# A change to a kernel

A Trainium2 kernel in raw Bass. Each change is traced through the code before it is run; then its result is given, and at the end why.

## The inputs

The reference program's inputs, by name, type and shape:

~~~text
x: float32 [3125, 256]
src: int32 [53125]
dst: int32 [53125]
L0_gnn_W: float32 [256, 256]
L0_gnn_b: float32 [256]
L0_gnn_alpha: float32 [1]
L0_mix_w_qkv: float32 [256, 768]
L0_mix_b_qkv: float32 [768]
L0_mix_kln_g: float32 [32]
L0_mix_kln_b: float32 [32]
L0_mix_vln_g: float32 [32]
L0_mix_vln_b: float32 [32]
L0_mix_w1: float32 [256, 256]
L0_mix_b1: float32 [256]
L0_mix_w2: float32 [256, 256]
L0_mix_b2: float32 [256]
L0_ffn_Wr: float32 [256, 8]
L0_ffn_br: float32 [8]
L0_ffn_W1: float32 [8, 256, 256]
L0_ffn_b1: float32 [8, 256]
L0_ffn_g1: float32 [8, 256]
L0_ffn_be1: float32 [8, 256]
L0_ffn_m1: float32 [8, 256]
L0_ffn_v1: float32 [8, 256]
L0_ffn_W2: float32 [8, 256, 256]
L0_ffn_b2: float32 [8, 256]
L0_ffn_g2: float32 [8, 256]
L0_ffn_be2: float32 [8, 256]
L0_ffn_m2: float32 [8, 256]
L0_ffn_v2: float32 [8, 256]
L0_ffn_Wo: float32 [8, 256, 256]
L0_ffn_bo: float32 [8, 256]
~~~

## The kernel

This version passes the check below. Parts that the changes do not touch are left out, as marked.

~~~python
import numpy as np
import concourse.bass as bass
from concourse import mybir
from contextlib import ExitStack
N, D, E = 3125, 256, 53125
P = 112
NT = 28
NP = P * NT
TG = 4
NG = NT // TG
GN = TG * P
LAST = N - (NT - 1) * P
EXP = 8
# ... lines 14 to 20 left out
KV_PEEL, KV_BODY, KV_LOOP = 4, 8, 2
KV_REST = KV_PEEL + KV_BODY * KV_LOOP
# ... lines 23 to 29 stand in the diff
LN_EPS, BN_EPS = 1e-5, 1e-3
O_WT, O_KV, O_W1, O_W2, O_WR, O_WQ = 0, 256, 768, 1024, 1280, 1288
# ... lines 32 to 35 left out
def build(nc, x_d, edges_d, wffn_d, bn_d, wsm_d, col_d, row_d, bo_d, out_d):
# ... lines 37 to 40 left out
    ds = bass.ds
    table_d = nc.dram_tensor("table_d", [NP, 2 * D], f16).ap()
    base_d = nc.dram_tensor("base_d", [NP, D], f32).ap()
# ... lines 44 to 49 stand in the diff
            return where.enter_context(nc.sbuf_tensor(name, shape, dt))
        def sem(name):
            return ctx.enter_context(nc.semaphore(name))
# ... lines 53 to 58 left out
        ident = sb("ident", [128, 128], f32)
# ... lines 60 to 63 left out
        wrs = sb("wrs", [128, 2, 2, EXP], f32r)
# ... lines 65 to 71 stand in the diff
        epsc = sb("epsc", [128, 1], f32)
# ... lines 73 to 78 left out
        pro = ExitStack()
# ... lines 80 to 110 left out
        fb_e = sb("fb_e", [EP, 2], i32, pro)
        fb_g = sb("fb_g", [EP, 2 * D], f16, pro)
        fb_o = sb("fb_o", [EP, P], f16, pro)
        fb_d = sb("fb_d", [EP, 1], f32, pro)
# ... lines 115 to 120 stand in the diff
        t2 = sb("t2", [128, 2, GN], f32)
        x2T = sb("x2T", [128, 2, 2, GN], f32r)
# ... lines 123 to 129 stand in the diff
        bst2 = sb("bst2", [P, 6], f32)
# ... lines 131 to 135 left out
        lg = sb("lg", [P, TG, EXP], f32)
# ... lines 137 to 144 stand in the diff
        wlo = sb("wlo", [128, EXP, 3, 2, D], f32r)
        t1 = sb("t1", [128, 2, GN], f32)
        h1 = sb("h1", [128, 2, 2, GN], f32r)
        h2 = sb("h2", [128, 2, 2, GN], f32r)
        B = [ctx.enter_context(nc.psum_tensor(f"bank{i}", [128, 512], f32)) for i in range(8)]
        TRP = [B[0], B[1]]
# ... lines 151 to 157 stand in the diff
        ML = B[7][:P, D + 2 * P:D + 2 * P + TG * EXP]
        S = {n: sem(n) for n in (
            "edges_in nxt_in x_in0 x_in1 x_in2 x_in3 wsm_in col_in row_in bn_in bo_in w_in0 w_in1 w_in2 w_in3 w_in4 w_in5 w_in6 w_in7 "
# ... lines 161 to 177 stand in the diff
        def settle(eng):
            eng.sem_inc(S["settled"], 1)
        def bc_out(ap, n):
            return ap.rearrange("p (o m) -> p o m", o=1).to_broadcast([ap.shape[0], n, ap.shape[1]])
        def bc_in(ap, m):
            return ap.rearrange("p (n o) -> p n o", o=1).to_broadcast([ap.shape[0], ap.shape[1], m])
        A_AT, X_AT, W_AT = (None, 0, 1, 2), (3, 4, 5, 6), 8
        NORM_AT = {2: 0, 3: 1, 5: 2}
        MP_BEFORE = (1, 2, 3, 4, 4, 4, 4, 4, 4)
        def alone(q):
            return isinstance(q, int) and q == 0
        def mt_of(q, t):
            return B[t % 2][:, 0:2 * P] if alone(q) else MT
        def mp_of(q, t):
# ... lines 192 to 197 stand in the diff
        def _(sp):
# ... lines 199 to 205 left out
            sp.dma_start(T["rowv"][:, :], row_d.to_broadcast([128, RW])).then_inc(S["row_in"], 16)
# ... lines 207 to 220 stand in the diff
            sp.dma_start(T["cnt_t"][:, :], cnt_d.rearrange("(t p) -> t p", p=P)).then_inc(S["cnt_in"], 16)
            ef = edges_d.rearrange("e two -> (e two)")
            sp.wait_ge(S["starts_sb"], 1)
            with sp.Fori(0, NT) as t:
                v = sp.value_load(starts[0:1, ds(t, 1)], min_val=0, max_val=E - WIN)
                sp.dma_start(win[:, ds(t, 1), :, :].rearrange("p o s two -> p o (s two)"),
                             ef[ds(v * 2, 2 * WIN)].rearrange("(p o k) -> p o k", p=128, o=1))\
                    .then_inc(S["win_in"], 16)
                sp.wait_ge(S["win_in"], (t + 1) * 16)
                settle(sp)
            def load_base(t, k):
                settle(sp)
                sp.dma_start(bs[:, k, 0, :], base_d[ds(t * P, P), :]).then_inc(S[f"bs_in{k}"], 16)
                sp.dma_start(bs[:, k, 1, :], self_d[ds(t * P, P), :]).then_inc(S[f"bs_in{k}"], 16)
            def load_xg(q):
                settle(sp)
                sp.dma_start(xg[:, :, :, :, :].rearrange("p t h c n -> p t (h c n)").bitcast(f32),
                             xnT_d[ds(q * TG, TG), :, :].rearrange("t p n -> p t n")).then_inc(S["xg_in"], 16)
            sp.sem_inc(S["out_sent"], 1)
            sp.wait_ge(S["base_out"], 64)
            sp.wait_ge(S["own_out"], 64)
            sp.wait_ge(S["fb_over"], 1)
            for k in range(XT):
                sp.wait_ge(S[f"xT_out{k}"], 16 * (NT // XT))
# ... lines 245 to 271 stand in the diff
            def link(ins):
# ... lines 273 to 279 stand in the diff
                          allow_small_or_imprecise_dtypes=True).then_inc(S["consts"], 1)
            pool.iota(tbase[:, :], [[P, NT]], base=0, channel_multiplier=0,
                      allow_small_or_imprecise_dtypes=True).then_inc(S["consts"], 1)
            pool.iota(iotaP[:, :], [[1, P]], base=0, channel_multiplier=0,
                      allow_small_or_imprecise_dtypes=True).then_inc(S["consts"], 1)
            link(pool.memset(ident[:, :], 0.0))
            pool.affine_select(out=ident[:, :], in_=ident[:, :], compare_op=ALU.not_equal, fill=1.0, base=0,
                               pattern=[[-1, 128]], channel_multiplier=1).then_inc(S["consts"], 1)
            link(pool.memset(T["ltri"][:, :], 1.0))
            pool.affine_select(out=T["ltri"][:, :], in_=T["ltri"][:, :], compare_op=ALU.is_gt, fill=0.0, base=0,
                               pattern=[[1, NT]], channel_multiplier=-1).then_inc(S["consts"], 1)
            pool.memset(T["ones"][:, :], 1.0).then_inc(S["consts"], 1)
            pool.memset(T["vsum"][:, :], 0.0).then_inc(S["consts"], 1)
            pool.memset(T["kvn"][:, :, :], 1.0).then_inc(S["consts"], 1)
# ... lines 294 to 296 left out
            pool.memset(fb_z[:, :], 0.0).then_inc(S["consts"], 1)
            pool.memset(T["kvs"][:, :, :], 0.0).then_inc(S["consts"], 1)
            pool.iota(posn[:, :], [[1, EC]], base=0, channel_multiplier=EC,
                      allow_small_or_imprecise_dtypes=True).then_inc(S["consts"], 1)
# ... lines 301 to 321 left out
                pool.tensor_copy(idx[:, k:k + 1, :], win[:, ds(t, 1), :, 0]).then_inc(S["idx_ready"], 1)
# ... lines 323 to 361 left out
            pool.sem_inc(S["fb_over"], 1)
            with pool.Fori(TG // 2, NT // 2 - 1) as i:
                tile_gathers(i * 2, 0)
                tile_gathers(i * 2 + 1, 1)
            tile_gathers(NT - 2, 0)
# ... lines 367 to 373 stand in the diff
                               bias=epsc[:P, :]).then_inc(S["ln_std"], 1)
                act.wait_ge(S["ln_ready"], i + 1)
                with act.Fori(7 * i, 7 * i + 7) as t:
                    act.activation(xn[:, ds(t, 1), :], x_all[:, ds(t, 1), :], ACT.Identity,
                                   bias=T["nmr"][:, ds(t, 1)], scale=T["rstd"][:, ds(t, 1)])\
                        .then_inc(S["xn_ready"], 1)
            act.wait_ge(S["xn_ready"], NT)
            act.wait_ge(S["bsc_ready"], 2)
# ... lines 382 to 387 stand in the diff
            act.activation(T["cnt_ab"][:, :], CNT[:CA, 0:CB], ACT.Copy).then_inc(S["cnt_sb"], 1)
            act.wait_ge(S["wkv_ready"], 2)
            act.activation(wkv[:, 0, :, :], wsm[:, :, O_KV:O_KV + 512], ACT.Copy).then_inc(S["wrest_hi"], 1)
            act.activation(T["sq"][0:33, :].bitcast(f32r), T["bkv"][:, :], ACT.Copy).then_inc(S["wrest_hi"], 1)
            act.activation(bkvs[0:32, :], T["bkv"][0:32, :], ACT.Copy).then_inc(S["wrest_hi"], 1)
            act.activation(onesr[:, :], T["one33"][:, :], ACT.Copy).then_inc(S["wrest_hi"], 1)
            act.wait_ge(S["deg_sb"], 1)
            act.activation(T["deg"][:, :], T["deg"][:, :], ACT.Sqrt).then_inc(S["deg_sqrt"], 1)
            def table_high(n, slot, used):
# ... lines 397 to 401 left out
                ins.then_inc(S["xs_hi"], 1)
# ... lines 403 to 405 left out
            def kv_copy(t, k):
                after(act, "tr_ps", t - 1)
                act.activation(T["xc"][:, k % 2:k % 2 + 1, :], xn[:, ds(t, 1), :], ACT.Copy).then_inc(S["xc_ready"], 1)
# ... lines 409 to 457 left out
            for c in range(2):
                act.activation(wms[:, 0, c, :], KVP[c][:, 0:D], ACT.Copy).then_inc(S["wm_hi"], 1)
            act.sem_inc(S["pro_over"], 1)
# ... lines 461 to 464 left out
            def weights_high(e):
                act.wait_ge(S[f"w_in{e}"], 16)
                act.activation(whi[:, e, :, :, :], wst[:, :, :, :] if e == 0 else wraw[:, e, :, :, :],
                               ACT.Copy).then_inc(S["w_hi"], 1)
            act.sem_inc(S["l1_act"], 1)
            act.sem_inc(S["l2_act"], 1)
            def expert_relu(l, g, e, after_mlp=False):
# ... lines 472 to 476 left out
                for c in range(2):
                    act.wait_ge(S[name + "_ps"], m * 2 + (c + 1))
                    act.activation(buf[:, c, :], banks[c][:, 0:GN], ACT.Relu, bias=bnbi[:, l, e, c:c + 1],
                                   scale=bnsc[:, l, e, c:c + 1]).then_inc(S[name + "_act"], 1)
# ... lines 481 to 489 stand in the diff
                for c in range(2):
                    act.wait_ge(S["g_ps"], q * 2 + (c + 1))
                    act.activation(t2[:, c, :], H2P[c][:, 0:GN], ACT.Gelu, bias=cm[:, c:c + 1]).then_inc(S["g_act"], 1)
                act.wait_ge(S["g_act"], q * 2 + 2)
                after(act, "mp_ps", q * 8 - 4)
                act.activation(gT[:, 0, :, :], t2[:, :, :], ACT.Copy).then_inc(S["g_hi"], 1)
            def agg_high(q, t):
                after(act, "mp_ps", q * 8 + t if t else q * 8 - 4)
                act.wait_ge(S["mt_ps"], (mt_count(q, A_AT[t]) if t else a0_count(q)) + 1)
                act.activation(aT[:, 0, :, :], mt_of(q, t).rearrange("p (c n) -> p c n", c=2), ACT.Copy)\
                    .then_inc(S["mt_hi"], 1)
            def x2_high(q, t):
                after(act, "l1_ps", q * 16)
                act.wait_ge(S["mt_ps"], mt_count(q, X_AT[t]) + 1)
                act.activation(x2T[:, 0, :, t * P:t * P + P], mt_of(q, t).rearrange("p (c n) -> p c n", c=2), ACT.Copy)\
                    .then_inc(S["mt_hi"], 1)
            def deviation(q, t):
                act.wait_ge(S["var_ready"], q * TG + (t + 1))
                act.activation(sd2[:, t:t + 1], mv2[:, t, 1:2], ACT.Sqrt, bias=epsc[:P, :]).then_inc(S["std_ready"], 1)
            def norm(q, t):
                act.wait_ge(S["nmr_ready"], q * TG + (t + 1))
                act.activation(xn2[:, t, :], x1[:, t, :], ACT.Identity, bias=nm2[:, t:t + 1],
                               scale=rs2[:, t:t + 1]).then_inc(S["xn2_ready"], 1)
# ... lines 513 to 518 stand in the diff
            load_weights(2)
# ... lines 520 to 539 left out
            softmax(0)
# ... lines 541 to 546 stand in the diff
                expert_relu(0, g, 1)
                expert_relu(1, g, 0, prepare)
                expert_high(0, g, 1)
                expert_high(1, g, 0)
                for e in range(1, EXP - 1):
                    if prepare and e in (1, 3, 5):
                        agg_low(q * TG + (e // 2 + 1))
                    expert_relu(0, g, e + 1)
                    if prepare and e == 6:
                        deviation(q, 3)
                    expert_relu(1, g, e)
                    if prepare and e in NORM_AT:
                        norm(q, NORM_AT[e])
                    if prepare and e == 6:
                        x2_high(q, 0)
                    expert_high(0, g, e + 1)
                    if prepare and e == 6:
                        x2_high(q, 1)
                    expert_high(1, g, e)
                    if prepare:
                        if e in (1, 2, 4):
                            deviation(q, e // 2)
                        if e in (1, 3, 5):
                            agg_high(q, e // 2 + 1)
                if prepare:
                    norm(q, 3)
                    x2_high(q, 2)
                if ahead:
                    agg_low(q * TG + TG)
                expert_relu(1, g, EXP - 1)
                if prepare:
                    x2_high(q, 3)
                expert_high(1, g, EXP - 1)
                if prepare:
# ... lines 581 to 590 stand in the diff
            def link(ins):
# ... lines 592 to 602 left out
            def row_scales(i):
# ... lines 604 to 606 left out
                dve.scalar_tensor_tensor(out=T["nmr"][:, w], in0=T["mv"][:, w, 0], scalar=-1.0, in1=T["rstd"][:, w],
                                         op0=ALU.mult, op1=ALU.mult).then_inc(S["ln_ready"], 1)
            def one_hots(c, k):
                after(dve, "one_free", c - 1)
                dve.tensor_tensor(oneA[:, k, :, :], iotaA[:, :, :],
                                  ab_f[:, 0, ds(c * CH, CH)].rearrange("p (o m) -> p o m", o=1)
                                  .to_broadcast([EP, CA, CH]), ALU.is_equal).then_inc(S["one_ready"], 1)
                dve.tensor_tensor(oneB[:, k, :, :], iotaB[:, :, :],
                                  ab_f[:, 1, ds(c * CH, CH)].rearrange("p (o m) -> p o m", o=1)
                                  .to_broadcast([EP, CB, CH]), ALU.is_equal).then_inc(S["one_ready"], 1)
# ... lines 617 to 625 left out
            link(dve.memset(viol[:, :], 0.0))
# ... lines 627 to 633 stand in the diff
            dve.tensor_tensor(viol[:, 0:EC - 1], edg[:, 0:EC - 1, 1], edg[:, 1:EC, 1], ALU.is_gt)
# ... lines 635 to 640 left out
            dve.wait_ge(S["consts"], CONSTS)
# ... lines 642 to 647 left out
            dve.tensor_scalar(T["bntmp"][:, :, :, :], bnv[:, :, 4, :, :], BN_EPS, None, ALU.add).then_inc(S["bn_v"], 1)
# ... lines 649 to 653 left out
            link(dve.tensor_tensor(bnsc[:, :, :, :], T["bntmp"][:, :, :, :], bnv[:, :, 1, :, :], ALU.mult))
            link(dve.tensor_tensor(T["bntmp"][:, :, :, :], bnv[:, :, 0, :, :], bnv[:, :, 3, :, :], ALU.subtract))
# ... lines 656 to 661 stand in the diff
                link(dve.reduce_sum(T["gm"][:, c, :], wv, axis=AX))
                link(dve.tensor_scalar(T["gm"][:, c, :], T["gm"][:, c, :], -1.0 / HC, None, ALU.mult))
                ins = dve.tensor_tensor(wv, wv, bc_in(T["gm"][:, c, :], HC), ALU.add)
# ... lines 665 to 671 left out
            dve.tensor_tensor(T["bkv"][:, :].rearrange("p (h d) -> p h d", d=HC), brow_v, bc_in(T["gb"][:, :], HC),
                              ALU.add).then_inc(S["wkv_ready"], 1)
# ... lines 674 to 851 left out
            dve.sem_inc(S["l1_lo"], 1)
            dve.sem_inc(S["l2_lo"], 1)
# ... lines 854 to 866 left out
            def agg_own(q, t, src):
                if t == 0:
                    after(dve, "mt_ps", mt_count(q - 1, A_AT[3]) + 1)
                else:
                    dve.wait_ge(S["mt_ps"], (mt_count(q, A_AT[t - 1]) if t > 1 else a0_count(q)) + 1)
                dve.wait_ge(S[f"bs_in{t % 2}"], q * 64 + (t // 2 * 32 + 32))
                dve.wait_ge(S["agg_evac"], q * TG + (t + 2))
                dve.scalar_tensor_tensor(out=ag2[:, :], in0=bs[:, t % 2, 1, :], scalar=ro[:, ds(q * TG + t, 1)],
                                         in1=src, op0=ALU.mult, op1=ALU.add).then_inc(S["ag_ready"], 1)
# ... lines 876 to 879 left out
            def agg_cut(q, t):
                dve.wait_ge(S["mt_hi"], q * 8 + (t + 1))
                dve.tensor_tensor(aT[:, 1, :, :], mt_of(q, t).rearrange("p (c n) -> p c n", c=2),
                                  aT[:, 0, :, :].bitcast(f32), ALU.subtract).then_inc(S["mt_lo"], 1)
            def x2_cut(q, t):
                w = slice(t * P, t * P + P)
                dve.wait_ge(S["mt_hi"], q * 8 + (t + 5))
                dve.tensor_tensor(x2T[:, 1, :, w], mt_of(q, t).rearrange("p (c n) -> p c n", c=2),
                                  x2T[:, 0, :, w].bitcast(f32), ALU.subtract).then_inc(S["mt_lo"], 1)
            def residual(q, t):
                dve.wait_ge(S["mp_ps"], q * 8 + (t + 1))
                dve.tensor_tensor(x1[:, t, :], mp_of(q, t), bs[:, t % 2, 0, :], ALU.add).then_inc(S["mp_free"], 1)
                dve.wait_ge(S["mp_free"], q * 8 + (t + 1))
                dve.bn_stats(bst2[:, :], x1[:, t, :]).then_inc(S["st_ready"], 1)
                dve.wait_ge(S["st_ready"], q * TG + (t + 1))
                settle(dve)
                dve.bn_aggr(mv2[:, t, :], bst2[:, :]).then_inc(S["var_ready"], 1)
            def scales(q, t):
# ... lines 898 to 900 left out
                dve.scalar_tensor_tensor(out=nm2[:, t:t + 1], in0=mv2[:, t, 0:1], scalar=-1.0, in1=rs2[:, t:t + 1],
                                         op0=ALU.mult, op1=ALU.mult).then_inc(S["nmr_ready"], 1)
            def softmax(q):
# ... lines 904 to 912 left out
                dve.reduce_sum(sm[:, :], lg2[:, :, :], axis=AX).then_inc(S["r_sum"], 1)
                dve.wait_ge(S["r_sum"], q * 2 + 1)
# ... lines 915 to 942 stand in the diff
            mlp(0)
# ... lines 944 to 962 left out
            weights_low(6)
# ... lines 964 to 983 stand in the diff
                        one_hot(q * TG + TG, e - 5)
                    if prepare and e in NORM_AT:
# ... lines 986 to 1007 stand in the diff
                    agg_add(q + 1, 0)
# ... lines 1009 to 1026 stand in the diff
                pe.wait_ge(S["one_ready"], c * 2 + 2)
                for j in range(CH):
                    ins = pe.matmul(CNT[:CA, 0:CB], oneA[:, k, :, j], oneB[:, k, :, j],
                                    start=first and j == 0, stop=last and j == CH - 1, skip_group_check=True)
# ... lines 1031 to 1038 left out
            pe.sem_inc(S["cnt_ps"], 1)
            ones = T["ones"]
            pe.wait_ge(S["consts"], CONSTS)
            pe.wait_ge(S["cnt_in"], 16)
            pe.transpose(CNT[:P, 128:128 + NT], T["cnt_t"][:, :], ident[:NT, :NT]).then_inc(S["cntT_ps"], 1)
# ... lines 1044 to 1078 left out
            def kv_turn(t, k):
# ... lines 1080 to 1084 left out
                if not const or t >= 3:
                    last = const and t - 3 == NT - 1
# ... lines 1087 to 1137 left out
            ins.then_inc(S["wm_ps"], 1)
# ... lines 1139 to 1149 stand in the diff
                    pe.wait_ge(S["mt_lo"], mt_count(g, X_AT[3]) + 1)
                pe.wait_ge(S["w_lo"], e + 1)
                after(pe, "l1_act", m * 2)
                for c in range(2):
# ... lines 1154 to 1158 left out
                    ins.then_inc(S["l1_ps"], 1)
            def layer2(g, e, after_mlp=False):
# ... lines 1161 to 1164 left out
                pe.wait_ge(S["l1_hi"], m + 1)
# ... lines 1166 to 1171 left out
                for c in range(2):
                    w = slice(128 * c, 128 * c + 128)
                    for k in range(2):
                        ins = pe.matmul(H2P[c][:, 0:GN], whi[:, e, 1, k, w], h1[:, 1, k, :], start=False, stop=k == 1)
                    ins.then_inc(S["l2_ps"], 1)
            def layer3(g, e):
# ... lines 1178 to 1192 stand in the diff
                for c in range(2):
                    w = slice(128 * c, 128 * c + 128)
                    for k in range(2):
                        pe.matmul(H2P[c][:, 0:GN], wms[:, 0, k, w], xg[:, :, 0, k, :], start=k == 0, stop=False)
                        pe.matmul(H2P[c][:, 0:GN], wms[:, 0, k, w], xg[:, :, 1, k, :], start=False, stop=False)
                        ins = pe.matmul(H2P[c][:, 0:GN], wms[:, 1, k, w], xg[:, :, 0, k, :], start=False, stop=k == 1)
                    ins.then_inc(S["g_ps"], 1)
            def small_bank(mt, mp):
                after(pe, "mt_lo", mt)
                after(pe, "mp_free", mp)
# ... lines 1203 to 1223 left out
            def project(q, t):
# ... lines 1225 to 1231 left out
                for i, (lhs, at, wts) in enumerate(((gT, w, w2s), (aT, slice(0, P), wgT))):
                    if i and alone(q):
                        pe.wait_ge(S["mt_lo"], t + 1)
# ... lines 1235 to 1238 left out
                ins.then_inc(S["mp_ps"], 1)
# ... lines 1240 to 1248 left out
                ins.then_inc(S["r_ps"], 1)
# ... lines 1250 to 1260 stand in the diff
            for t in range(TG):
# ... lines 1262 to 1268 left out
            layer1(0, 0)
# ... lines 1270 to 1294 stand in the diff
                    if prepare and e in (1, 2, 4):
                        project(q, e // 2)
                    if prepare and e == 6:
                        x2_transpose(q, 0)
                    layer3(g, e - 1)
                    if prepare and e in (1, 3, 5):
                        agg_transpose(q, e // 2 + 1)
                    if prepare and e == 6:
                        x2_transpose(q, 1)
                if ahead:
                    agg(q * TG + TG, 1)
                if prepare:
                    x2_transpose(q, 2)
                layer2(g, EXP - 1)
                if prepare:
                    x2_transpose(q, 3)
                layer3(g, EXP - 2)
                if prepare:
# ... lines 1313 to 1322 stand in the diff
    a = {k: np.asarray(v) for k, v in inputs.items()}
# ... lines 1324 to 1346 left out
~~~

## The check

Each version is built for the chip and then run in the instruction-level simulator with its race detector on. The run must end, and the outputs must be finite and agree with the reference within bounds. A version can fail by a data race, a semaphore race, a deadlock, NaN or inf, wrong values, a read of memory that it has not written, or a refusal by the build. The simulator fills memory that was never written with NaN and refuses most reads of bytes that still belong to an earlier tile. The race detector takes semaphore waits and drains, with what follows from them, as order. Queue order serves between TensorE's matmuls and transposes, except in the row-tile case below; on another engine it does not order a compute instruction's write after an earlier compute instruction's read, whatever the distance. It also counts as data races, when nothing orders them, two engines on one PSUM bank and 32-partition quadrant, reads included; two matmuls from different row tiles of one tiling mode into one bank and quadrant; and two Pool instructions in which different Q7 cores both read or both write the same 16 partitions, the cores being counted from each operand's start partition. A wait on an engine's compute instruction covers its earlier compute instructions. Most reads of SBUF or PSUM bytes last written under another tensor's name are refused, padding included.

## Change 1, to the kernel above

~~~diff
--- before.py
+++ after.py
@@ -23,7 +23,7 @@
 UNIT_TURNS = (2, 6)
 XT = 4
 TB_SLOTS = 7
-CONSTS = 16
+CONSTS = 15
 WS = WIN // 128
 US = 8
 SCALE = 2048.0
@@ -44,6 +44,7 @@
     self_d = nc.dram_tensor("self_d", [NP, D], f32).ap()
     xnT_d = nc.dram_tensor("xnT_d", [NT, 128, 4 * P], f32).ap()
     cnt_d = nc.dram_tensor("cnt_d", [NP], f32).ap()
+    wt_d = nc.dram_tensor("wt_d", [3, EXP * TG, P], f32).ap()
     ctx = ExitStack()
     with ctx:
         def sb(name, shape, dt, where=ctx):
@@ -65,7 +66,7 @@
         bnsc = sb("bnsc", [128, 2, EXP, 2], f32)
         bnbi = sb("bnbi", [128, 2, EXP, 2], f32)
         cm = sb("cm", [128, 2], f32)
-        bo4 = sb("bo4", [32, TG, D], f32)
+        bos = sb("bos", [3 * EXP, D], f32r)
         rd = sb("rd", [P, NT], f32)
         ro = sb("ro", [P, NT], f32)
         br_b = sb("br_b", [P, EXP], f32)
@@ -115,6 +116,8 @@
         fb_w = sb("fb_w", [EP, 3, NT], f32, pro)
         fb_z = sb("fb_z", [EP, 512], f16, pro)
         wst = sb("wst", [128, 3, 2, D], f32, pro)
+        bo_f = sb("bo_f", [EXP, D], f32, pro)
+        bo_h = sb("bo_h", [EXP, 2, D], f32r, pro)
         pro.close()
         xg = sb("xg", [128, TG, 2, 2, P], f32r)
         bs = sb("bs", [P, 2, 2, D], f32)
@@ -123,7 +126,8 @@
         gT = sb("gT", [128, 2, 2, GN], f32r)
         x1 = sb("x1", [P, TG, D], f32)
         xb = ags
-        acc = sb("acc", [P, TG, D], f32)
+        ysb = sb("ysb", [128, 2, GN], f32)
+        wb = sb("wb", [128, 2, GN], f32)
         ag1 = sb("ag1", [P, D], f32)
         ag2 = sb("ag2", [P, D], f32)
         aT = sb("aT", [128, 2, 2, P], f32r)
@@ -137,8 +141,8 @@
         lg2 = sb("lg2", [P, TG, EXP], f32)
         mx = sb("mx", [P, TG], f32)
         sm = sb("sm", [P, TG], f32)
-        wn = sb("wn", [P, TG, EXP], f32)
-        wT = sb("wT", [TG * EXP, P], f32)
+        wn = sb("wn", [P, EXP, TG], f32)
+        wT = sb("wT", [EXP * TG, 3, P], f32)
         whi = sb("whi", [128, EXP, 3, 2, D], f32r)
         with ExitStack() as raw:
             wraw = sb("wraw", [128, EXP, 3, 2, D], f32, raw)
@@ -151,7 +155,7 @@
         KVP = [B[2], B[3]]
         KA, KS, CNT, MSC = B[4], B[5], B[6], B[7]
         H1P, H2P = [B[0], B[1]], [B[2], B[3]]
-        YP = [B[4][:P, 0:D], B[4][:P, D:2 * D], B[5][:P, 0:D], B[5][:P, D:2 * D]]
+        YP = [B[4], B[5]]
         AGG = B[6]
         MP = B[7][:P, 0:D]
         MT = B[7][:, D:D + 2 * P]
@@ -161,17 +165,18 @@
             "settled consts pool_link dve_link dve_loop_link "
             "base_mul bsc_ready ln_var ln_std ln_ready xn_ready one_ready one_free cnt_ps cnt_sb cnt_out cnt_in tot_sb cntT_ps "
             "start_ps starts_sb stf_sb flag_ps flag_sb deg_sb deg_sqrt dinv_sb base_out "
-            "xs_hi tb_ready tb_out0 tb_out1 tb_out2 tb_out3 tb_out4 tb_out5 tb_out6 own_out win_in idx_ready "
+            "xs_hi tb_ready tb_out0 tb_out1 tb_out2 tb_out3 tb_out4 tb_out5 tb_out6 own_out win_in idx_ready bo_hi bo_lo "
             "wkv_ready wrest_hi wrest_lo w_hi w_lo bn_v bn_sd bn_ready rT_ps rT_sb wm_ps wm_hi wm_lo pro_over "
             "xc_ready tr_ps xT_hi xT_lo xT_out0 xT_out1 xT_out2 xT_out3 kv_ps sq_ready s2_ready sd_ready kn_ready v_added kv_sum kvs_sb "
             "fb_zero fb_link fb_wt fb_idx fb_gath fb_oh fb_mm fb_sum fb_res fb_scaled fb_add fb_over "
             "gath0 gath1 dl_ready unit_done oh_ready agg_evac alo_ready ag_ready "
             "mt_ps mt_hi mt_lo mp_ps mp_free st_ready var_ready std_ready rs_ready nmr_ready xn2_ready "
             "g_ps g_act g_hi g_lo r_ps r_lg r_max r_sub r_exp r_sum w_ready xg_in bs_in0 bs_in1 "
-            "l1_ps l1_act l1_hi l1_lo l2_ps l2_act l2_hi l2_lo y_ps y_used out_sent"
+            "l1_ps l1_act l1_hi l1_lo l2_ps l2_act l2_mul l2_hi l2_lo "
+            "wt_hi wt_out wb_in0 wb_in1 wr_in wr_used l3_done y_evac held out_sent"
         ).split()}
         block = ctx.enter_context(nc.Block())
-        FROM_ONE = ("l1_act", "l1_lo", "l2_act", "l2_lo", "y_ps", "out_sent")
+        FROM_ONE = ("l1_act", "l1_lo", "l2_act", "l2_lo", "out_sent")
         def after(eng, name, value):
             if not isinstance(value, int) or value > 0:
                 eng.wait_ge(S[name], value + 1 if name in FROM_ONE else value)
@@ -192,6 +197,10 @@
             return B[5][:P, 0:D] if alone(q) and t % 2 else MP
         def mt_count(q, at):
             return q * 9 + (1 + at)
+        def out_count(g):
+            return (g + 1) * 8 + (0 if isinstance(g, int) and g == NG - 1 else 4)
+        def out_of(g, t):
+            return B[t][:P, 0:D] if isinstance(g, int) and g == NG - 1 else MP
         def a0_count(q):
             return 0 if alone(q) else q * 9 - 1
         @block.sync
@@ -207,14 +216,16 @@
             sp.dma_start(T["bn"][:, :, :, :, :], bn_d).then_inc(S["bn_in"], 16)
             sp.dma_start(T["col"][:, :], col_d).then_inc(S["col_in"], 16)
             sp.dma_start(wsm[:, :, :], wsm_d).then_inc(S["wsm_in"], 16)
-            sp.wait_ge(S["consts"], 1)
-            for t in range(TG):
-                sp.dma_start(bo4[EXP * t:EXP * t + EXP, t, :], bo_d).then_inc(S["bo_in"], 16)
+            sp.dma_start(bo_f[:, :], bo_d).then_inc(S["bo_in"], 16)
             sp.dma_start(wst[:, :, :, :], wffn_d[:, 0, :, :, :]).then_inc(S["w_in0"], 16)
             for i in range(4):
                 sp.wait_ge(S["xn_ready"], 7 * i + 7)
                 sp.dma_start(self_d.rearrange("(t p) d -> p t d", p=P)[:, 7 * i:7 * i + 7, :],
                              xn[:, 7 * i:7 * i + 7, :]).then_inc(S["own_out"], 16)
+            sp.wait_ge(S["bo_hi"], 1)
+            sp.wait_ge(S["bo_lo"], 1)
+            for r, part in enumerate((0, 0, 1)):
+                sp.dma_start(bos[EXP * r:EXP * r + EXP, :], bo_h[:, part, :]).then_inc(S["bo_in"], 16)
             sp.wait_ge(S["cnt_sb"], 1)
             sp.dma_start(cnt_d.rearrange("(a b) -> a b", b=CB), T["cnt_ab"][:, :]).then_inc(S["cnt_out"], 16)
             sp.wait_ge(S["cnt_out"], 16)
@@ -245,27 +256,62 @@
             load_xg(0)
             for t in range(2):
                 load_base(t, t % 2)
-            def group_loads(q, tiles):
-                for t in range(tiles):
-                    sp.wait_ge(S["mp_free"], q * 8 + (t + 1))
-                    load_base(q * TG + (t + 2), t % 2)
+            ov = out_d.rearrange("(g t p) d -> g p t d", t=TG, p=P)
+            def store(g):
+                sp.wait_ge(S["mp_free"], out_count(g) + TG)
+                settle(sp)
+                sp.dma_start(ov[ds(g, 1)].rearrange("g p t d -> p (g t) d"), xb[:, :, :]).then_inc(S["out_sent"], 16)
+            def send_weights(g, last):
+                after(sp, "l2_mul", g * EXP)
+                after(sp, "wr_used", g)
+                sp.wait_ge(S["mt_lo"], mt_count(g, W_AT - last) + 1)
+                settle(sp)
+                sp.dma_start(wt_d.rearrange("k r n -> r k n"), wT[:, :, :]).then_inc(S["wt_out"], 16)
+                sp.wait_ge(S["wt_out"], g * 16 + 16)
+            def load_weight(g, e):
+                settle(sp)
+                sp.dma_start(wb[:, e % 2, :],
+                             wt_d[0:1, TG * e:TG * e + TG, :].rearrange("k t n -> k (t n)").to_broadcast([128, GN]))\
+                    .then_inc(S[f"wb_in{e % 2}"], 16)
+            def load_rows(g):
+                rows = wt_d.rearrange("k (e t) n -> (k e) (t n)", t=TG)
+                sp.dma_start(wb[0:2 * EXP, 1, :], rows[EXP:3 * EXP, :]).then_inc(S["wr_in"], 16)
+                sp.dma_start(wb[2 * EXP:3 * EXP, 1, :], rows[EXP:2 * EXP, :]).then_inc(S["wr_in"], 16)
+            def next_base(q, t):
+                sp.wait_ge(S["mp_free"], q * 8 + (t + 1))
+                load_base(q * TG + (t + 2), t % 2)
+            def group(g, prepare, ahead):
+                q, last = g + 1, int(not prepare)
+                send_weights(g, last)
+                load_weight(g, 0)
+                load_rows(g)
+                if ahead:
+                    sp.wait_ge(S["g_ps"], g * 2 + 4)
+                    load_xg(g + 2)
+                if not isinstance(g, int) or g:
+                    store(g - 1)
+                sp.wait_ge(S["wr_used"], g + 1)
+                load_weight(g, 1)
+                for e in range(EXP - 2):
+                    if prepare and e in (1, 2, 4) and (ahead or e < 4):
+                        next_base(q, e // 2)
+                    sp.wait_ge(S["l2_mul"], g * EXP + (e + 1))
+                    load_weight(g, e + 2)
+                if ahead:
+                    next_base(q, 3)
             sp.wait_ge(S["g_ps"], 2)
             load_xg(1)
-            group_loads(0, TG)
-            ov = out_d.rearrange("(g t p) d -> g p t d", t=TG, p=P)
-            def store(g):
-                sp.wait_ge(S["y_used"], (g + 1) * (EXP * TG))
-                settle(sp)
-                sp.dma_start(ov[ds(g, 1)].rearrange("g p t d -> p (g t) d"), acc[:, :, :]).then_inc(S["out_sent"], 16)
-            with sp.Fori(0, NG - 2) as g:
-                sp.wait_ge(S["g_ps"], g * 2 + 4)
-                load_xg(g + 2)
-                group_loads(g + 1, TG)
-                store(g)
-            group_loads(NG - 1, 2)
-            store(NG - 2)
-            store(NG - 1)
-            after(sp, "out_sent", NG * 16)
+            for t in range(TG):
+                next_base(0, t)
+            group(0, True, True)
+            with sp.Fori(1, NG - 2) as g:
+                group(g, True, True)
+            group(NG - 2, True, False)
+            group(NG - 1, False, False)
+            for t in range(TG):
+                sp.wait_ge(S["mp_free"], out_count(NG - 1) + (t + 1))
+                sp.dma_start(ov[NG - 1, :, t, :], xb[:, t, :]).then_inc(S["out_sent"], 16)
+            after(sp, "out_sent", (NG - 1 + TG) * 16)
         @block.gpsimd
         def _(pool):
             n = [0]
@@ -273,7 +319,6 @@
                 n[0] += 1
                 ins.then_inc(S["pool_link"], 1)
                 pool.wait_ge(S["pool_link"], n[0])
-            pool.memset(bo4[:, :, :], 0.0).then_inc(S["consts"], 1)
             pool.memset(epsc[:, :], LN_EPS).then_inc(S["consts"], 1)
             for dst, m in ((iotaA, CA), (iotaB, CB), (iota_rep, P)):
                 pool.iota(dst[:, :, :], [[1, m], [0, dst.shape[2]]], base=0, channel_multiplier=0,
@@ -367,7 +412,7 @@
             tile_gathers(NT - 1, 1, False)
         @block.scalar
         def _(act):
-            act.wait_ge(S["consts"], 2)
+            act.wait_ge(S["consts"], 1)
             for i in range(4):
                 act.wait_ge(S["ln_var"], 7 * i + 7)
                 act.activation(T["rstd"][:, 7 * i:7 * i + 7], T["mv"][:, 7 * i:7 * i + 7, 1], ACT.Sqrt,
@@ -382,6 +427,8 @@
             with act.Fori(0, NT) as t:
                 act.activation(x_all[:, ds(t, 1), :], x_all[:, ds(t, 1), :], ACT.Identity,
                                bias=T["bbi"][:, ds(t, 1)], scale=T["bsc"][:, ds(t, 1)]).then_inc(S["base_mul"], 1)
+            act.wait_ge(S["bo_in"], 16)
+            act.activation(bo_h[:, 0, :], bo_f[:, :], ACT.Copy).then_inc(S["bo_hi"], 1)
             act.wait_ge(S["bn_v"], 1)
             act.activation(T["bntmp"][:, :, :, :], T["bntmp"][:, :, :, :], ACT.Sqrt).then_inc(S["bn_sd"], 1)
             act.wait_ge(S["cnt_ps"], 1)
@@ -481,9 +528,11 @@
             def expert_high(l, g, e):
                 name, buf, hi = (("l1", t1, h1), ("l2", t2, h2))[l]
                 m = g * EXP + e
-                after(act, name + "_act", m * 2 + 2)
                 if l:
-                    after(act, "y_ps", m * TG)
+                    after(act, "l2_mul", m + 1)
+                    after(act, "l3_done", m)
+                else:
+                    after(act, name + "_act", m * 2 + 2)
                 act.activation(hi[:, 0, :, :], buf[:, :, :], ACT.Copy).then_inc(S[name + "_hi"], 1)
             def mlp(q):
                 after(act, "l2_lo", (q - 1) * EXP)
@@ -513,6 +562,11 @@
             def softmax(q):
                 act.wait_ge(S["r_sub"], q + 1)
                 act.activation(lg2[:, :, :], lg[:, :, :], ACT.Exp).then_inc(S["r_exp"], 1)
+            def y_out(g):
+                act.wait_ge(S["l3_done"], (g + 1) * EXP)
+                if not isinstance(g, int) or g:
+                    act.wait_ge(S["mp_ps"], out_count(g - 1) + TG)
+                act.activation(ysb[:, 0, :], YP[0][:, 0:GN], ACT.Copy).then_inc(S["y_evac"], 1)
             def load_weights(e):
                 act.dma_start(wraw[:, e, :, :, :], wffn_d[:, e, :, :, :]).then_inc(S[f"w_in{e}"], 16)
             load_weights(1)
@@ -541,6 +595,8 @@
             weights_high(7)
             def group(g, prepare, ahead):
                 q = g + 1
+                if not isinstance(g, int) or g:
+                    y_out(g - 1)
                 if prepare:
                     agg_high(q, 0)
                     mlp(q)
@@ -581,10 +637,12 @@
                     expert_relu(0, q, 0)
                     expert_high(0, q, 0)
                     softmax(q)
-            with act.Fori(0, NG - 2) as g:
+            group(0, True, True)
+            with act.Fori(1, NG - 2) as g:
                 group(g, True, True)
             group(NG - 2, True, False)
             group(NG - 1, False, False)
+            y_out(NG - 1)
         @block.vector
         def _(dve):
             n = [0]
@@ -627,7 +685,7 @@
             row_stats(2)
             row_scales(1)
             row_stats(3)
-            dve.wait_ge(S["consts"], 4)
+            dve.wait_ge(S["consts"], 3)
             one_hots(0, 0)
             row_scales(2)
             one_hots(1, 1)
@@ -656,6 +714,9 @@
             link(dve.tensor_tensor(T["bntmp"][:, :, :, :], T["bntmp"][:, :, :, :], bnsc[:, :, :, :], ALU.mult))
             dve.tensor_tensor(bnbi[:, :, :, :], T["bntmp"][:, :, :, :], bnv[:, :, 2, :, :], ALU.add)\
                 .then_inc(S["bn_ready"], 1)
+            dve.wait_ge(S["bo_hi"], 1)
+            dve.tensor_tensor(bo_h[:, 1, :], bo_f[:, :], bo_h[:, 0, :].bitcast(f32), ALU.subtract)\
+                .then_inc(S["bo_lo"], 1)
             dve.wait_ge(S["wsm_in"], 16)
             for c in range(2):
                 wv = wsm[:, c, O_KV:O_KV + 512].rearrange("p (h d) -> p h d", d=HC)
@@ -915,28 +976,34 @@
                 dve.reciprocal(sm[:, :], sm[:, :]).then_inc(S["r_sum"], 1)
             def router_weights(q):
                 dve.wait_ge(S["r_sum"], q * 2 + 2)
-                after(dve, "y_used", q * (EXP * TG))
-                dve.tensor_tensor(wn[:, :, :], lg2[:, :, :], bc_in(sm[:, :], EXP), ALU.mult).then_inc(S["w_ready"], 1)
+                dve.tensor_tensor(wn[:, :, :].rearrange("p e t -> p t e"), lg2[:, :, :], bc_in(sm[:, :], EXP), ALU.mult).then_inc(S["w_ready"], 1)
             def w_transposed(g, last):
                 dve.wait_ge(S["mt_ps"], mt_count(g, W_AT - last) + 1)
-                dve.tensor_copy(wT[:, :], MT[0:TG * EXP, 0:P]).then_inc(S["mt_lo"], 1)
-            def add_bias(g, t):
-                dve.wait_ge(S["mp_ps"], g * 8 + (t + 5))
-                dve.tensor_tensor(xb[:, t, :], MP, x1[:, t, :], ALU.add).then_inc(S["mp_free"], 1)
-            def add_expert(g, e):
-                for t in range(TG):
-                    i = g * (EXP * TG) + (e * TG + t)
-                    if t % 2 == 0:
-                        after(dve, "y_ps", i + 2)
-                    if e == 0:
-                        dve.wait_ge(S["mp_free"], g * 8 + (t + 5))
-                        dve.wait_ge(S["w_ready"], g + 1)
-                        after(dve, "out_sent", g * 16)
-                    else:
-                        dve.wait_ge(S["y_used"], i - 3)
-                    dve.scalar_tensor_tensor(out=acc[:, t, :], in0=YP[t], scalar=wn[:, t, e:e + 1],
-                                             in1=xb[:, t, :] if e == 0 else acc[:, t, :],
-                                             op0=ALU.mult, op1=ALU.add).then_inc(S["y_used"], 1)
+                after(dve, "wt_out", g * 16)
+                w = MT[0:EXP * TG, 0:P]
+                dve.tensor_copy(wT[:, 0, :], w)
+                dve.tensor_copy(wT[:, 1, :].bitcast(f32r), w).then_inc(S["wt_hi"], 1)
+                dve.wait_ge(S["wt_hi"], g + 1)
+                dve.tensor_tensor(wT[:, 2, :].bitcast(f32r), w, wT[:, 1, :], ALU.subtract).then_inc(S["mt_lo"], 1)
+            def y_out(g):
+                dve.wait_ge(S["l3_done"], (g + 1) * EXP)
+                if not isinstance(g, int) or g:
+                    dve.wait_ge(S["mp_ps"], out_count(g - 1) + TG)
+                dve.tensor_copy(ysb[:, 1, :], YP[1][:, 0:GN]).then_inc(S["y_evac"], 1)
+            def out_add(g, t):
+                dve.wait_ge(S["mp_ps"], out_count(g) + (t + 1))
+                if t == 0:
+                    dve.wait_ge(S["held"], g + 1)
+                dve.tensor_tensor(xb[:, t, :], out_of(g, t), xb[:, t, :], ALU.add).then_inc(S["mp_free"], 1)
+            def hold(g):
+                after(dve, "out_sent", g * 16)
+                dve.tensor_copy(xb[:, :, :], x1[:, :, :]).then_inc(S["held"], 1)
+            def weigh(g, e):
+                m = g * EXP + e
+                after(dve, "l2_act", m * 2 + 2)
+                dve.wait_ge(S[f"wb_in{e % 2}"], (g * (EXP // 2) + (e // 2 + 1)) * 16)
+                dve.tensor_tensor(t2[:, :, :], t2[:, :, :], bc_out(wb[:, e % 2, :], 2), ALU.mult)\
+                    .then_inc(S["l2_mul"], 1)
             agg_own(0, 0, ags[:, 0, :])
             agg_cut(0, 0)
             weights_low(0)
@@ -964,20 +1031,29 @@
             weights_low(7)
             def group(g, prepare, ahead):
                 q = g + 1
+                sent = not isinstance(g, int) or g > 0
+                if sent:
+                    y_out(g - 1)
                 if prepare:
                     agg_cut(q, 0)
                 w_transposed(g, int(not prepare))
+                if sent:
+                    out_add(g - 1, 0)
                 if prepare:
                     mlp(q)
-                add_bias(g, 0)
+                if sent:
+                    out_add(g - 1, 1)
                 if prepare:
                     one_hot(q * TG + 1, 1)
-                add_bias(g, 1)
                 cut_low("l1", g, 1)
+                if sent:
+                    out_add(g - 1, 2)
+                    out_add(g - 1, 3)
+                else:
+                    dve.sem_inc(S["mp_free"], TG)
+                weigh(g, 0)
                 cut_low("l2", g, 0)
                 for e in range(1, EXP - 1):
-                    if e == 1:
-                        add_bias(g, 2)
                     if prepare and e < 5:
                         one_hot(q * TG + (e + 3) // 2, (e + 1) % 2)
                     if ahead and e >= 5:
@@ -986,22 +1062,22 @@
                         scales(q, NORM_AT[e])
                     if prepare and e in (1, 3, 5):
                         agg_add(q, e // 2 + 1)
-                    if e == 1:
-                        add_bias(g, 3)
                     if prepare and e == 6:
                         residual(q, 3)
                     if prepare and e == 6:
                         x2_cut(q, 0)
                     cut_low("l1", g, e + 1)
+                    if e == 1:
+                        hold(g)
                     if prepare and e in (1, 2, 4):
                         residual(q, e // 2)
                     if prepare and e == 6:
                         scales(q, 3)
                         x2_cut(q, 1)
+                    weigh(g, e)
                     cut_low("l2", g, e)
                     if prepare and e in (1, 3, 5):
                         agg_cut(q, e // 2 + 1)
-                    add_expert(g, e - 1)
                 if prepare:
                     x2_cut(q, 2)
                 if ahead:
@@ -1009,18 +1085,20 @@
                     one_hot(q * TG + (TG + 1), 0)
                 if prepare:
                     x2_cut(q, 3)
+                weigh(g, EXP - 1)
                 cut_low("l2", g, EXP - 1)
-                add_expert(g, EXP - 2)
                 if prepare:
                     cut_low("l1", q, 0)
                     softmax(q)
-                add_expert(g, EXP - 1)
-                if prepare:
                     router_weights(q)
-            with dve.Fori(0, NG - 2) as g:
+            group(0, True, True)
+            with dve.Fori(1, NG - 2) as g:
                 group(g, True, True)
             group(NG - 2, True, False)
             group(NG - 1, False, False)
+            y_out(NG - 1)
+            for t in range(TG):
+                out_add(NG - 1, t)
         @block.tensor
         def _(pe):
             def count(c, k, first=False, last=False):
@@ -1139,11 +1217,10 @@
             pe.wait_ge(S["wm_lo"], 3)
             pe.wait_ge(S["wrest_lo"], 5)
             pe.sem_inc(S["pro_over"], 1)
-            pe.wait_ge(S["bo_in"], 16 * TG)
+            pe.wait_ge(S["bo_in"], 16 * 4)
             pe.wait_ge(S["bn_ready"], 1)
             def three(out, hi, lo, whi_, wlo_):
                 return [(whi_, hi), (whi_, lo), (wlo_, hi)]
-            pe.sem_inc(S["y_ps"], 1)
             def layer1(g, e):
                 m = g * EXP + e
                 if e == 0:
@@ -1178,15 +1255,21 @@
                 m = g * EXP + e
                 pe.wait_ge(S["l2_hi"], m + 1)
                 after(pe, "l2_lo", m + 1)
-                for t in range(TG):
-                    w = slice(t * P, t * P + P)
-                    if e and t % 2 == 0:
-                        pe.wait_ge(S["y_used"], m * TG + (t - 2))
+                for c in range(2):
+                    w, out = slice(128 * c, 128 * c + 128), YP[c][:, 0:GN]
                     for k in range(2):
-                        pe.matmul(YP[t], h2[:, 0, k, w], whi[:, e, 2, k, :], start=k == 0, stop=False)
-                        pe.matmul(YP[t], h2[:, 0, k, w], wlo[:, e, 2, k, :], start=False, stop=False)
-                        ins = pe.matmul(YP[t], h2[:, 1, k, w], whi[:, e, 2, k, :], start=False, stop=k == 1)
-                    ins.then_inc(S["y_ps"], 1)
+                        pe.matmul(out, whi[:, e, 2, k, w], h2[:, 0, k, :], start=False, stop=False)
+                        pe.matmul(out, wlo[:, e, 2, k, w], h2[:, 0, k, :], start=False, stop=False)
+                        ins = pe.matmul(out, whi[:, e, 2, k, w], h2[:, 1, k, :], start=False,
+                                        stop=e == EXP - 1 and k == 1)
+                ins.then_inc(S["l3_done"], 1)
+            def bias(g):
+                pe.wait_ge(S["wr_in"], g * 32 + 32)
+                after(pe, "y_evac", g * 2)
+                for c in range(2):
+                    ins = pe.matmul(YP[c][:, 0:GN], bos[:, 128 * c:128 * c + 128],
+                                    wb[0:3 * EXP, 1, :].bitcast(f32r), start=True, stop=False)
+                ins.then_inc(S["wr_used"], 1)
             def mlp(q):
                 pe.wait_ge(S["xg_in"], q * 16 + 16)
                 after(pe, "l2_act", (q - 1) * (2 * EXP))
@@ -1250,11 +1333,19 @@
             def w_transpose(g, last):
                 pe.wait_ge(S["w_ready"], g + 1)
                 small_bank(mt_count(g, W_AT - last), g * 8 + 4)
-                pe.transpose(MT[0:TG * EXP, 0:P], wn[:, :, :].rearrange("p t e -> p (t e)"), ident[:P, :P])\
+                pe.transpose(MT[0:EXP * TG, 0:P], wn[:, :, :].rearrange("p e t -> p (e t)"), ident[:P, :P])\
                     .then_inc(S["mt_ps"], 1)
-            def bias(g, t, last):
-                small_bank(mt_count(g, W_AT - last) + 1, g * 8 + (4 + t))
-                pe.matmul(MP, wT[:, :], bo4[:, t, :], start=True, stop=True).then_inc(S["mp_ps"], 1)
+            def out_transpose(g, t, last):
+                pe.wait_ge(S["y_evac"], g * 2 + 2)
+                if isinstance(g, int) and g == NG - 1:
+                    pe.wait_ge(S["l1_act"], NG * EXP * 2 + 1)
+                    pe.wait_ge(S["l2_act"], NG * EXP * 2 + 1)
+                else:
+                    small_bank(mt_count(g + 1, W_AT - last) + 1, out_count(g) + t)
+                for c in range(2):
+                    ins = pe.transpose(out_of(g, t)[:, 128 * c:128 * c + 128], ysb[:, c, t * P:t * P + P],
+                                       ident[:, :])
+                ins.then_inc(S["mp_ps"], 1)
             agg_transpose(0, 0)
             mlp(0)
             agg(TG, 0)
@@ -1270,25 +1361,32 @@
             route(0)
             def group(g, prepare, ahead):
                 q, last = g + 1, int(not prepare)
+                sent = not isinstance(g, int) or g > 0
                 if prepare:
                     agg_transpose(q, 0)
                     agg(q * TG + 1, 0)
                     mlp(q)
                 w_transpose(g, last)
+                if sent:
+                    out_transpose(g - 1, 0, last)
                 layer1(g, 1)
-                bias(g, 0, last)
+                if sent:
+                    out_transpose(g - 1, 1, last)
                 layer2(g, 0, prepare)
-                bias(g, 1, last)
+                if sent:
+                    out_transpose(g - 1, 2, last)
+                else:
+                    pe.sem_inc(S["mp_ps"], TG)
                 for e in range(1, EXP - 1):
                     if prepare and e < 6:
                         agg(q * TG + (e + 2) // 2, e % 2)
                     if ahead and e == 6:
                         agg(q * TG + TG, 0)
-                    if e == 1:
-                        bias(g, 2, last)
+                    if e == 1 and sent:
+                        out_transpose(g - 1, 3, last)
                     layer1(g, e + 1)
                     if e == 1:
-                        bias(g, 3, last)
+                        bias(g)
                     if prepare and e == 6:
                         project(q, 3)
                     layer2(g, e)
@@ -1313,10 +1411,13 @@
                     layer1(q, 0)
                     route(q)
                 layer3(g, EXP - 1)
-            with pe.Fori(0, NG - 2) as g:
+            group(0, True, True)
+            with pe.Fori(1, NG - 2) as g:
                 group(g, True, True)
             group(NG - 2, True, False)
             group(NG - 1, False, False)
+            for t in range(TG):
+                out_transpose(NG - 1, t, 1)
 def kernel(**inputs):
     import concourse.bacc as _bacc
     from concourse.bass_utils import run_bass_kernel_spmd as _run
~~~

### Trace

1. Hunks in order.
- CONSTS 16→15. `wt_d` is a new DRAM tensor [3, 32, 112].
- `bo4` becomes `bos` [24, 256], with staging tensors `bo_f` and `bo_h`.
- `acc` goes; `ysb` and `wb` [128, 2, 448] arrive. `wn` and `wT` are reshaped. `YP` becomes banks B4 and B5.
- Semaphores `y_ps` and `y_used` go; `bo_hi bo_lo l2_mul wt_hi wt_out wb_in0/1 wr_in wr_used l3_done y_evac held` arrive.
- `out_count` and `out_of` are added.
- sync: loads of `bos`, the weight round trip through DRAM, rescheduled base loads and stores.
- Pool: one memset removed. scalar: `bo_h` high part, `expert_high` waits, `y_out`.
- vector: `bo_h` low part, `w_transposed`, `y_out`, `out_add`, `hold`, `weigh`. `add_bias` and `add_expert` go.
- tensor: `layer3` with swapped operands, `bias`, `out_transpose`. Group 0 is peeled on the engines.

2. Constants. Only the `bo4` memset leaves `consts`, so the total falls by one to 15. It came first, so scalar's threshold moves 2→1 (`epsc`) and vector's 4→3 (`iotaA`, `iotaB`). Both match.

3. `bo_in`. The first DMA brings 16, and scalar waits for 16. The other three are issued only after `bo_hi` and `bo_lo`, so nothing else can fill that count. PE waits for `16 * 4` = 64, and 1+3 DMAs give 64. `bos` rows 0-7 and 8-15 hold the high part, 16-23 the low part. `load_rows` puts weight planes 1, 2, 1 on those rows: hi·hi, hi·lo, lo·hi. Consistent.

4. Space. The persistent tensors lose 4096 (`bo4`) + 4096 (`acc`) + 448 (`wT`) = 8640 bytes per partition. They gain 3584 + 3584 + 1024 + 1344 = 9536. Net growth is 896 bytes. `bo_f` and `bo_h` sit in the scoped prologue area. The total cannot be formed from the printed lines.

5. Does the `mp_ps`/`mp_free` count hold? Projections for q=0 give 4. Group 0 adds TG through `sem_inc` (8), then projections for q=1 give 12. Group 1 transposes group 0: `out_count(0)` = 12, ending at 16. In group 6, `out_count(5)` = 52 ends at 56, and `out_count(6)` = 56 follows at once because no projections intervene. The counts close.

6. Weight round trip. Vector writes planes 0 and 1 of `wT`, waits `wt_hi`, then writes plane 2 and increments `mt_lo`. `send_weights` waits for that count and then for `wt_out`, g*16+16. Before overwriting `wt_d` it waits `l2_mul` g*8 and `wr_used` g, which cover every reader of the old weights. Slot 1 of `wb` first carries the bias rows; `load_weight(g, 1)` waits `wr_used` g+1. For e=2 in group 0, slot 0 is refilled after `l2_mul` ≥ 1, and `weigh` waits `wb_in0` ≥ 32. The last, e=7, waits `wb_in1` ≥ 64. Closed.

7. Expert data. `weigh` rewrites `t2` in place after `l2_act`; `expert_high` waits `l2_mul` m+1 and `l3_done` m before writing `h2`. With m=0 the `l3_done` wait is correctly skipped. `l3_done` is one increment per expert on the last matmul, and the Trainium skill states that matmuls complete in program order.

8. PSUM accumulation. At e=1 PE runs `bias(g)` with `start=True` on both YP banks, then `layer2(g, 1)`, then `layer3(g, 0)` with `start=False`. The bias opens each bank over 448 columns, and all later outputs have the same columns and partitions. From group 1 on, `bias` waits `y_evac` g*2, so both evacuations precede the new start. The increments from scalar and vector are both demanded by that even total; neither can stand in for the other.

9. Output transposes: input [128, 112] against `ident` [128, 128] gives [112, 128], and two halves fill `MP`. The last group uses B0-B3 after `l1_act` and `l2_act` reach 113, their final values. Each `out_add` reads its own bank. No bank conflict there.

10. Are the uses of `xb` ordered? `hold(1)` waits `out_sent` 17, which is the initial 1 plus `store(0)`. That store waited `mp_free` 16, so the earlier `out_add` results and their DMA read are complete. `out_add(g, 0)` waits `held` g+1 before reading `xb`. The xb side closes.

11. Is the `x1` side ordered? `hold(g)` reads all of `x1`:
`dve.tensor_copy(xb[:, :, :], x1[:, :, :]).then_inc(S["held"], 1)`.
In the group loop at e=1 it is followed immediately by `residual(q, e // 2)`, that is `residual(q, 0)`, which writes
`dve.tensor_tensor(x1[:, t, :], mp_of(q, t), bs[:, t % 2, 0, :], ALU.add)`.
The only wait between them is `dve.wait_ge(S["mp_ps"], q * 8 + (t + 1))`. For group 0 this is `mp_ps` ≥ 9, raised by `project(1, 0)`.

12. Can that wait imply that `hold(0)` is complete? `hold` raises only `held`, and the sole wait on `held` is in `out_add`, whose first call is in group 1. Lines of `project` are left out, but they are untouched and cannot name this new semaphore. Nor could they wait on a later vector instruction, since the next one is `residual(1, 0)` itself, which awaits the projection. The printed dependency `small_bank` uses older `mp_free` and `mt_lo` counts. The preceding `cut_low("l1", g, 2)` is issued before `hold`, so a wait on it would not cover `hold` either.

13. Does vector queue order serve? By the check, queue order on an engine other than TensorE does not order a write after an earlier read. The Trainium skill's VectorE page warns against relying on the pipeline DRAIN for a same-engine read-after-write; the write-after-read case is settled by the check. There is no drain between the two. So the read of `x1[:, 0, :]` by `hold(0)` and the write by `residual(1, 0)` are unordered. The removed code read `x1` slice by slice: `add_bias(g, 0)` raised `mp_free`, which the later `small_bank` waits covered before the projection. The single late copy lost that chain.

14. Remaining places. `residual(q, 1)` at e=2 also writes what `hold` read, but `residual(q, 0)` has by then waited for the `mp_free` increment of its own add, a vector compute instruction issued after `hold`, so that pair is ordered. `wn` is rewritten only after its transpose was waited through `mt_ps`. Sync order shows no cycle: `store(g-1)` needs only transposes placed before `bias(g)`, and `load_xg(g+2)` needs `mlp(g+1)`, which precedes both.

15. Weighing. Counts, banks, the DRAM round trip and accumulation close. The pair `hold(0)` / `residual(1, 0)` on `x1[:, 0, :]` has no ordering wait on any schedule, and it recurs in every preparing group. Values would probably come out right, so the race detector is what should stop this version. The forecast is a data race on `x1`.

Verdict before the run: it fails with a data race (chance of passing: 8 in 100).

### Result

The version was refused by the build.

~~~text
ValueError: only gpsimd can initiate dmas that cast (dtypes that differ, or float32r to float32r), but attempted to cast in_=AP(tensor=SBTensorHandle(name='bo_h', shape=VecI64([8, 2, 256]), dtype=dt.float32r, base_partition=0, manual_sbuf_range=None, manual_base_name=None, donated_from=None), offset=0, ap=[[512, 8], [1, 256]], const_val=None, runtime_checks=(), dep_tracking_offset=None) to out=AP(tensor=SBTensorHandle(name='bos', shape=VecI64([24, 256]), dtype=dt.float32r, base_partition=0, manual_sbuf_range=None, manual_base_name=None, donated_from=None), offset=0, ap=[[256, 8], [1, 256]], const_val=None, runtime_checks=(), dep_tracking_offset=None)
  line 1445, in kernel: build(nc, *args, out)
  line 206, in build: @block.sync
  line 228, in _: sp.dma_start(bos[EXP * r:EXP * r + EXP, :], bo_h[:, part, :]).then_inc(S["bo_in"], 16)
~~~

## Trying a fix

The message says that only gpsimd may start a casting DMA, and that float32r to float32r counts as one. `in_` is `bo_h`, `out` is `bos`, both float32r, in the copy that change 1 added to sync. Only bytes must move, so both sides need an f32 view, as `load_xg` gives its destination; the other printed new DMAs are f32 throughout. Two hidden faults are mended too. Steps 11 to 13 hold: `hold` must wait on `held` before `residual` rewrites `x1`. And `bo_h` lies in `pro`, whose bytes later tensors reuse, while only PE awaits `bo_in` 64, after its `pro_over` increment. Sync should await 64 before it starts the `cnt_d` chain, on which the rest of the prologue likely rests.

~~~diff
--- before.py
+++ after.py
@@ -226,5 +226,7 @@
             sp.wait_ge(S["bo_lo"], 1)
             for r, part in enumerate((0, 0, 1)):
-                sp.dma_start(bos[EXP * r:EXP * r + EXP, :], bo_h[:, part, :]).then_inc(S["bo_in"], 16)
+                sp.dma_start(bos[EXP * r:EXP * r + EXP, :].bitcast(f32),
+                             bo_h[:, part, :].bitcast(f32)).then_inc(S["bo_in"], 16)
+            sp.wait_ge(S["bo_in"], 16 * 4)
             sp.wait_ge(S["cnt_sb"], 1)
             sp.dma_start(cnt_d.rearrange("(a b) -> a b", b=CB), T["cnt_ab"][:, :]).then_inc(S["cnt_out"], 16)
@@ -999,4 +1001,5 @@
                 after(dve, "out_sent", g * 16)
                 dve.tensor_copy(xb[:, :, :], x1[:, :, :]).then_inc(S["held"], 1)
+                dve.wait_ge(S["held"], g + 1)
             def weigh(g, e):
                 m = g * EXP + e
~~~

With f32 on both sides the DMA casts nothing and the rounded bits arrive unchanged. The `held` wait names the copy just issued, so it cannot deadlock and orders the read of `x1` before the next write. The `bo_in` wait counts four DMAs already issued by sync. The risk is a further race in left-out lines that the refusal hid. Chance of passing: 62 in 100.

The patched version passed the check.

The version passes, so the build accepts the f32 views and the race detector finds nothing. The hunks were not run apart, so no run proves either wait needed, and nothing ran on a chip. The views cure the refusal for the check. The `bo_in` wait, called a mended fault, guesses at left-out lines and adds order: sync starts the `cnt_d` chain only after all four bias copies have landed. "f32 throughout" presumes the dtypes of `ags`, `bo_d` and `out_d`, which are not printed.

## Why change 1 failed

The deciding rule is the Trainium skill's, on its DMA page: a cast during DMA is for gpsimd alone, and a float32r source is read as float32, so a float32r destination always casts.

The old bias load did not meet it, because `bo4` was declared `f32`. `load_xg`, whose destination `xg` is `f32r`, is protected by its `.bitcast(f32)` against the float32 `xnT_d`.

For `x1` the rule is the check's: vector queue order does not order a write after an earlier read.

On a chip. The build refuses this version, so no program exists and nothing reaches a chip.

The trace in hindsight. Step 3 went wrong. It counted `bo_in` to 64, matched the rows of `bos` to the weight planes and ended "Consistent." It never set the dtypes of the three new transfers beside their issuing engine. The declarations `bos = sb("bos", [3 * EXP, D], f32r)` and `bo_h = sb("bo_h", [EXP, 2, D], f32r, pro)` are printed, and so is `load_xg` with its `.bitcast(f32)`.

Step 15 therefore ranked the faults wrongly: a build refusal comes before any race.

Steps 11 to 13 named a second fault, `hold(0)` reading `x1` against `residual(1, 0)` writing it. No run shows it, because the refused version was never simulated. The patched version does not have it: `hold` ends with a wait for `held` ≥ g + 1, the increment of its own copy. That wait precedes all `residual` calls of the same group.

The trace did not ask when the reads of `bo_h` end, although its bytes are released at `pro.close()`. The printed lines do not show which later tensor takes them, or what its first write waits for, so whether that was a fault stays open.

To carry over. When a change adds a `dma_start` from the sync or scalar engine, write down the dtype of both operands as issued. Dtypes that differ make a cast, which only gpsimd may start, and float32r to float32r counts as one too. Where only the bytes of a float32r tensor must move, viewing both operands as float32 avoids it.
